# A change to a kernel

A Trainium2 kernel in Tile for eight cores. Each change is traced through the code before it is run; then its result is given, and at the end why.

## The inputs

From the reference program:

~~~python
kernel_name = 'mk_decoder_postln_d1_seqx_r8_d5aff5'
~~~

The reference program's inputs, by name, type and shape, before any split over the cores:

~~~text
x: bfloat16 [64, 64, 256]
ctx_2048: bfloat16 [64, 64, 256]
mask_1xSxS2_ff0: bfloat16 [1, 64, 64]
L0_attn_qkv: bfloat16 [256, 768]
L0_attn_o_proj: bfloat16 [256, 256]
L0_attn_gamma: bfloat16 [256]
L0_attn_beta: bfloat16 [256]
L0_xattn_Wq: bfloat16 [256, 2048]
L0_xattn_bq: bfloat16 [2048]
L0_xattn_Wk: bfloat16 [256, 512]
L0_xattn_bk: bfloat16 [512]
L0_xattn_Wv: bfloat16 [256, 512]
L0_xattn_bv: bfloat16 [512]
L0_xattn_Wo: bfloat16 [2048, 256]
L0_xattn_qn_w: bfloat16 [128]
L0_xattn_kn_w: bfloat16 [128]
L0_ffn_gate_w: bfloat16 [64, 256]
L0_ffn_gu_w: bfloat16 [64, 128, 256]
L0_ffn_dp_w: bfloat16 [64, 256, 64]
L0_ffn_sh_gate_w: bfloat16 [64, 256]
L0_ffn_sh_up_w: bfloat16 [64, 256]
L0_ffn_sh_down_w: bfloat16 [256, 64]
L0_ffn_sh_gate1_w: bfloat16 [1, 256]
~~~

## The kernel

This version passes the check below.

~~~python
import math
from contextlib import ExitStack
import concourse.bass as bass
from concourse import mybir
from concourse.kernels.custom_comms.mesh import tile_mesh_allgather_device
F32 = mybir.dt.float32
BF = mybir.dt.bfloat16
ALU = mybir.AluOpType
AF = mybir.ActivationFunctionType
AX = mybir.AxisListType
GROUPS = [list(range(8))]
SH = ("core_a", "core_b", "hbm")
NT = 4
def input_shard_spec():
    return {
        "x": (SH, None, None),
        "ctx_2048": (SH, None, None),
        "L0_ffn_gu_w": (None, SH, None),
        "L0_ffn_dp_w": (None, SH, None),
    }
def interleave(*gens):
    gens = list(gens)
    while gens:
        for g in list(gens):
            if next(g, "end") == "end":
                gens.remove(g)
def skewed(gens, skew):
    live = dict(enumerate(gens))
    step = 0
    while live:
        for t in list(live):
            if step >= t * skew and next(live[t], "end") == "end":
                del live[t]
        step += 1
def kernel(tc, ins, outs):
    nc = tc.nc
    out = outs[0]
    V, S, G, T = nc.vector, nc.scalar, nc.gpsimd, nc.tensor
    with ExitStack() as st:
        sb = st.enter_context(tc.sbuf_pool(name="const", bufs=1))
        wk = st.enter_context(tc.sbuf_pool(name="work", bufs=2))
        w4 = st.enter_context(tc.sbuf_pool(name="work4", bufs=4))
        w1 = st.enter_context(tc.sbuf_pool(name="work1", bufs=1))
        wb = st.enter_context(tc.sbuf_pool(name="big", bufs=12))
        wm = st.enter_context(tc.sbuf_pool(name="mid", bufs=6))
        psT = st.enter_context(tc.psum_pool(name="psT", bufs=2))
        psA = st.enter_context(tc.psum_pool(name="psA", bufs=5))
        psG = psA
        psO = st.enter_context(tc.psum_pool(name="psO", bufs=1))
        S.preload_act_table_set("natural_log_exp_and_others")
        def load(name, shape, src, eng=None, dt=BF):
            t = sb.tile(shape, dt, name=name)
            (eng or nc.sync).dma_start(out=t[:], in_=src)
            return t
        xf = ins["x"].rearrange("b s h -> (b s) h")
        x_sb = load("x_sb", [128, NT, 256], xf.rearrange("(t p) h -> p t h", p=128))
        rows = sb.tile([6, 128], BF, name="rows")
        S.dma_start(out=rows[0:2, :], in_=ins["L0_attn_gamma"].rearrange("(k p) -> k p", p=128))
        S.dma_start(out=rows[2:4, :], in_=ins["L0_attn_beta"].rearrange("(k p) -> k p", p=128))
        qkv = load("qkv", [128, 2, 768], ins["L0_attn_qkv"].rearrange("(k p) n -> p k n", p=128))
        ctx = load("ctx", [128, NT, 256], ins["ctx_2048"].rearrange("b s h -> (b s) h").rearrange("(t p) h -> p t h", p=128))
        rows2 = sb.tile([4, 128], BF, name="rows2")
        S.dma_start(out=rows2[0:1, :], in_=ins["L0_xattn_qn_w"][:].unsqueeze(0))
        S.dma_start(out=rows2[1:2, :], in_=ins["L0_xattn_kn_w"][:].unsqueeze(0))
        S.dma_start(out=rows2[2:4, :], in_=ins["L0_ffn_sh_gate1_w"].rearrange("o (k p) -> (o k) p", p=128))
        Wk = load("Wk", [128, 2, 512], ins["L0_xattn_Wk"].rearrange("(k p) n -> p k n", p=128))
        brow = sb.tile([128, 3072], BF, name="brow")
        V.memset(brow[:], 0.0)
        G.dma_start(out=brow[0:1, 2048:2560], in_=ins["L0_xattn_bk"][:].unsqueeze(0))
        G.dma_start(out=brow[0:1, 2560:3072], in_=ins["L0_xattn_bv"][:].unsqueeze(0))
        G.dma_start(out=brow[0:1, 0:2048], in_=ins["L0_xattn_bq"][:].unsqueeze(0))
        msk = sb.tile([128, 64], BF, name="msk")
        for i in range(2):
            G.dma_start(out=msk[i * 64:(i + 1) * 64, :], in_=ins["mask_1xSxS2_ff0"][0])
        Wv = load("Wv", [128, 2, 512], ins["L0_xattn_Wv"].rearrange("(k p) n -> p k n", p=128))
        wo1 = load("wo1", [128, 2, 256], ins["L0_attn_o_proj"].rearrange("(k p) n -> p k n", p=128))
        gun = wb.tile([128, 8, 256], BF, name="gun", tag="b")
        dpn = wb.tile([128, 32, 64], BF, name="dpn", tag="b")
        gv = ins["L0_ffn_gu_w"].rearrange("e (q j) h -> j e q h", j=2)
        for j in range(2):
            nc.sync.dma_start(out=gun[j * 64:(j + 1) * 64, :, :], in_=gv[j])
        Wq = w1.tile([128, 2, 2048], BF, name="Wq", tag="wqe")
        nc.sync.dma_start(out=Wq[:], in_=ins["L0_xattn_Wq"].rearrange("(k p) n -> p k n", p=128))
        for j in range(2):
            nc.sync.dma_start(out=dpn[j * 64:(j + 1) * 64, :, :], in_=ins["L0_ffn_dp_w"][:, :, :])
        Wo = load("Wo", [128, 16, 256], ins["L0_xattn_Wo"].rearrange("(k p) n -> p k n", p=128))
        gwn = load("gwn", [64, 256], ins["L0_ffn_gate_w"][:, :])
        shn = sb.tile([128, 256], BF, name="shn")
        nc.sync.dma_start(out=shn[0:64, :], in_=ins["L0_ffn_sh_gate_w"][:, :])
        nc.sync.dma_start(out=shn[64:128, :], in_=ins["L0_ffn_sh_up_w"][:, :])
        shd = load("shd", [128, 2, 64], ins["L0_ffn_sh_down_w"].rearrange("(k p) i -> p k i", k=2))
        ident = sb.tile([128, 128], BF, name="ident")
        G.memset(ident[:], 0.0)
        G.affine_select(out=ident[:], in_=ident[:], compare_op=ALU.not_equal, fill=1.0, base=0,
                        pattern=[[-1, 128]], channel_multiplier=1)
        cm = sb.tile([128, 128], F32, name="cm")
        G.memset(cm[:], 0.0)
        G.affine_select(out=cm[:], in_=cm[:], compare_op=ALU.is_ge, fill=-1e30, base=0,
                        pattern=[[-1, 128]], channel_multiplier=1)
        G.affine_select(out=cm[:, 0:64], in_=cm[:, 0:64], compare_op=ALU.is_ge, fill=-1e30, base=63,
                        pattern=[[0, 64]], channel_multiplier=-1)
        ones = sb.tile([128, 1], BF, name="ones")
        V.memset(ones[:], 1.0)
        orow = sb.tile([128, 128], BF, name="orow")
        V.memset(orow[:], 1.0)
        e5 = sb.tile([128, 1], F32, name="e5")
        V.memset(e5[:], 1e-5)
        e6 = sb.tile([128, 1], F32, name="e6")
        V.memset(e6[:], 1e-6)
        lsc = sb.tile([128, 1], F32, name="lsc")
        V.memset(lsc[:], -0.5 * math.log(128.0))
        def rstd_of(dst, var, eps, scale=1.0, bias2=None):
            S.activation(dst, var, AF.Ln, bias=eps[:], scale=scale)
            if bias2 is None:
                S.activation(dst, dst, AF.Exp, scale=-0.5)
            else:
                S.activation(dst, dst, AF.Exp, scale=-0.5, bias=bias2[:])
        def ln_stats(y):
            stt = w4.tile([128, 6], F32, name="bnst")
            V.bn_stats(out=stt[:], in_=y)
            mv = w4.tile([128, 2], F32, name="bnmv")
            V.bn_aggr(out=mv[:], in_=stt[:])
            rs = w4.tile([128, 1], F32, name="bnrs")
            rstd_of(rs[:], mv[:, 1:2], e5)
            return mv, rs
        def ln_apply(eng, dst, y, mv, rs):
            eng.tensor_scalar(out=dst, in0=y, scalar1=mv[:, 0:1], scalar2=rs[:], op0=ALU.subtract, op1=ALU.mult)
        tpp = psT.tile([128, 6], BF, name="tp")
        T.transpose(tpp[:], rows[:], ident[0:6, 0:6])
        prA = sb.tile([128, 6], F32, name="prA")
        V.tensor_copy(out=prA[:, 0:4], in_=tpp[:, 0:4])
        gam = [prA[:, k:k + 1] for k in range(2)]
        bet = [prA[:, 2 + k:3 + k] for k in range(2)]
        xnT = sb.tile([128, 2, 512], BF, name="xnT")
        for t in range(NT):
            xn = wk.tile([128, 256], BF, name="xn")
            mv, rs = ln_stats(x_sb[:, t, :])
            ln_apply(V, xn[:], x_sb[:, t, :], mv, rs)
            tp = psT.tile([128, 2, 128], BF, name="tp")
            for k in range(2):
                T.transpose(tp[:, k, :], xn[:, k * 128:(k + 1) * 128], ident[:])
            for k in range(2):
                V.tensor_scalar(out=xnT[:, k, t * 128:(t + 1) * 128], in0=tp[:, k, :], scalar1=gam[k],
                                scalar2=bet[k], op0=ALU.mult, op1=ALU.add)
        x2x = wb.tile([128, NT, 256], F32, name="x2x", tag="b")
        G.tensor_tensor(out=x2x[:], in0=x_sb[:], in1=x_sb[:], op=ALU.add)
        qk1 = wb.tile([128, 4, 512], BF, name="qk1", tag="b")
        for m in range(4):
            ps = psA.tile([128, 512], F32, name="mm", tag="mm")
            for k in range(2):
                T.matmul(ps[:], lhsT=qkv[:, k, m * 128:(m + 1) * 128], rhs=xnT[:, k, :], start=k == 0, stop=k == 1)
            S.copy(qk1[:, m, :], ps[:])
        v1 = sb.tile([128, NT, 256], BF, name="v1")
        for t2 in range(2):
            ps = psA.tile([128, 512], F32, name="mm", tag="mm")
            for u in range(2):
                t = t2 * 2 + u
                for k in range(2):
                    T.matmul(ps[:, u * 256:(u + 1) * 256], lhsT=xnT[:, k, t * 128:(t + 1) * 128],
                             rhs=qkv[:, k, 512:768], start=k == 0, stop=k == 1)
            S.copy(v1[:, t2 * 2:t2 * 2 + 2, :].rearrange("p t n -> p (t n)"), ps[:])
        x1f = sb.tile([128, NT, 256], F32, name="x1f")
        x1 = sb.tile([128, NT, 256], BF, name="x1")
        x2 = sb.tile([128, NT, 256], F32, name="x2")
        x2T = sb.tile([128, 2, 512], BF, name="x2T")
        WT = sb.tile([128, 512], BF, name="WT")
        sg = sb.tile([128, NT], F32, name="sg")
        def self_tile(t):
            ts = slice(t * 128, (t + 1) * 128)
            sps = psA.tile([128, 128], F32, name="mm", tag="mm")
            for k in range(2):
                T.matmul(sps[:], lhsT=qk1[:, k, ts], rhs=qk1[:, 2 + k, ts], start=k == 0, stop=k == 1)
            ssb = wk.tile([128, 128], F32, name="ssb")
            V.scalar_tensor_tensor(out=ssb[:], in0=sps[:], scalar=1.0 / 16, in1=cm[:], op0=ALU.mult, op1=ALU.add)
            mx = w4.tile([128, 1], F32, name="mx1")
            V.tensor_reduce(out=mx[:], in_=ssb[:], axis=AX.X, op=ALU.max, negate=True)
            yield
            p1 = wk.tile([128, 128], BF, name="p1")
            sm = w4.tile([128, 1], F32, name="sm1")
            S.activation(p1[:], ssb[:], AF.Exp, bias=mx[:], accum_out=sm[:])
            V.reciprocal(out=sm[:], in_=sm[:])
            tp = psT.tile([128, 128], BF, name="tp")
            T.transpose(tp[:], p1[:], ident[:])
            pT = wk.tile([128, 128], BF, name="pT1")
            V.tensor_copy(out=pT[:], in_=tp[:])
            yield
            aps = psA.tile([128, 2, 128], F32, name="mm", tag="mm")
            for k in range(2):
                T.matmul(aps[:, k, :], lhsT=v1[:, t, k * 128:(k + 1) * 128], rhs=pT[:], start=True, stop=True)
            aT = wk.tile([128, 2, 128], BF, name="aT1")
            S.copy(aT[:], aps[:])
            yield
            ops = psA.tile([128, 256], F32, name="mm", tag="mm")
            for k in range(2):
                T.matmul(ops[:], lhsT=aT[:, k, :], rhs=wo1[:, k, :], start=k == 0, stop=k == 1)
            y = w4.tile([128, 256], F32, name="y")
            V.scalar_tensor_tensor(out=y[:], in0=ops[:], scalar=sm[:], in1=x2x[:, t, :], op0=ALU.mult, op1=ALU.add)
            mv, rs = ln_stats(y[:])
            ln_apply(V, x1[:, t, :], y[:], mv, rs)
            ln_apply(G, x1f[:, t, :], y[:], mv, rs)
            yield
        interleave(*[self_tile(t) for t in range(NT)])
        tpp = psT.tile([128, 4], BF, name="tp")
        T.transpose(tpp[:], rows2[:], ident[0:4, 0:4])
        prB = sb.tile([128, 4], F32, name="prB")
        V.tensor_copy(out=prB[:], in_=tpp[:])
        wqk = sb.tile([128, 1], F32, name="wqk")
        V.tensor_tensor(out=wqk[:], in0=prB[:, 0:1], in1=prB[:, 1:2], op=ALU.mult)
        gul = wb.tile([128, 2, 8, 128], BF, name="gul", tag="b")
        for k in range(2):
            tp = psT.tile([128, 8, 128], BF, name="tp")
            for q in range(8):
                T.transpose(tp[:, q, :], gun[:, q, k * 128:(k + 1) * 128], ident[:])
            S.copy(gul[:, k], tp[:])
        dpl = wb.tile([128, 32, 32], BF, name="dpl", tag="b")
        for j in range(2):
            js = slice(j * 64, (j + 1) * 64)
            G.tensor_copy(out=dpl[js], in_=dpn[js].rearrange("p h (q j) -> p j q h", j=2)[:, j])
        guT = sb.tile([128, 8, 2048], BF, name="guT")
        tile_mesh_allgather_device(tc, guT[:], gul[:].rearrange("p k q e -> p (k q e)"), "R p f -> S p R f",
                                   replica_groups=GROUPS)
        dpT = sb.tile([128, 8, 1024], BF, name="dpT")
        tile_mesh_allgather_device(tc, dpT[:], dpl[:].rearrange("p q h -> p (q h)"), "R p f -> S p R f",
                                   replica_groups=GROUPS)
        guv = guT[:].rearrange("p r (k q e) -> p r k q e", k=2, q=8)
        dpv = dpT[:].rearrange("p r (q h) -> p q r h", q=32)
        ctxT = sb.tile([128, 2, 512], BF, name="ctxT")
        kT = sb.tile([128, 4, 512], BF, name="kT")
        v2 = sb.tile([128, NT, 512], BF, name="v2")
        def kv_tile(t):
            ts = slice(t * 128, (t + 1) * 128)
            tp = psT.tile([128, 2, 128], BF, name="tp")
            for k in range(2):
                T.transpose(tp[:, k, :], ctx[:, t, k * 128:(k + 1) * 128], ident[:])
            V.tensor_copy(out=ctxT[:, :, ts], in_=tp[:])
            yield
            ps = psA.tile([128, 4, 128], F32, name="mm", tag="mm")
            psf = ps[:].rearrange("p k d -> p (k d)")
            T.matmul(psf, lhsT=orow[:], rhs=brow[:, 2048:2560], start=True, stop=False)
            for k in range(2):
                T.matmul(psf, lhsT=ctxT[:, k, ts], rhs=Wk[:, k, :], start=False, stop=k == 1)
            ksq = wk.tile([128, 4, 128], BF, name="ksq")
            S.activation(ksq[:], ps[:], AF.Square)
            kss = w4.tile([128, 4], F32, name="kss")
            V.tensor_reduce(out=kss[:], in_=ksq[:], axis=AX.X, op=ALU.add)
            rstd_of(kss[:], kss[:], e6, 1.0 / 128, lsc)
            kn = wk.tile([128, 4, 128], BF, name="kn")
            V.tensor_tensor(out=kn[:], in0=ps[:], in1=kss[:].unsqueeze(2).to_broadcast([128, 4, 128]), op=ALU.mult)
            yield
            tp = psT.tile([128, 4, 128], BF, name="tp")
            for k in range(4):
                T.transpose(tp[:, k, :], kn[:, k, :], ident[:])
            S.activation(kT[:, :, ts], tp[:], AF.Copy, scale=wqk[:])
            ps = psA.tile([128, 512], F32, name="mm", tag="mm")
            T.matmul(ps[:], lhsT=orow[:], rhs=brow[:, 2560:3072], start=True, stop=False)
            for k in range(2):
                T.matmul(ps[:], lhsT=ctxT[:, k, ts], rhs=Wv[:, k, :], start=False, stop=k == 1)
            S.copy(v2[:, t, :], ps[:])
            yield
        interleave(*[kv_tile(t) for t in range(NT)])
        gwT = sb.tile([128, 2, 65], BF, name="gwT")
        tp = psT.tile([128, 2, 64], BF, name="tp")
        for k in range(2):
            T.transpose(tp[:, k, :], gwn[:, k * 128:(k + 1) * 128], ident[0:64, 0:64])
        V.tensor_copy(out=gwT[:, :, 0:64], in_=tp[:])
        V.tensor_copy(out=gwT[:, :, 64], in_=prB[:, 2:4])
        shT = sb.tile([128, 2, 128], BF, name="shT")
        tp = psT.tile([128, 2, 128], BF, name="tp")
        for k in range(2):
            T.transpose(tp[:, k, :], shn[:, k * 128:(k + 1) * 128], ident[:])
        V.tensor_copy(out=shT[:], in_=tp[:])
        sps = psT.tile([64, 2, 128], BF, name="tp")
        for k in range(2):
            T.transpose(sps[:, k, :], shd[:, k, :], ident[:])
        sdT = sb.tile([64, 2, 128], BF, name="sdT")
        V.tensor_copy(out=sdT[:], in_=sps[:])
        def cross_tile(t):
            tp = psT.tile([128, 2, 128], BF, name="tp")
            for k in range(2):
                T.transpose(tp[:, k, :], x1[:, t, k * 128:(k + 1) * 128], ident[:])
            x1T = wk.tile([128, 2, 128], BF, name="x1T")
            V.tensor_copy(out=x1T[:], in_=tp[:])
            yield
            qT = wb.tile([128, 2, 16, 64], BF, name="qT", tag="b")
            sq = wb.tile([128, 2, 16, 64], BF, name="sq", tag="b")
            for g in range(4):
                ps = psA.tile([128, 4, 128], F32, name="mm", tag="mm")
                for h in range(4):
                    hh = slice((g * 4 + h) * 128, (g * 4 + h + 1) * 128)
                    T.matmul(ps[:, h, :], lhsT=brow[:, hh], rhs=orow[:], start=True, stop=False)
                    for k in range(2):
                        T.matmul(ps[:, h, :], lhsT=Wq[:, k, hh], rhs=x1T[:, k, :], start=False, stop=k == 1)
                qs = qT[:, :, g * 4:(g + 1) * 4, :]
                S.copy(qs.rearrange("p b h s -> p h b s"), ps[:].rearrange("p h (b s) -> p h b s", b=2))
                G.tensor_tensor(out=sq[:, :, g * 4:(g + 1) * 4, :], in0=qs, in1=qs, op=ALU.mult)
                if g % 2:
                    yield
            ss = psA.tile([128, 8, 2], F32, name="mm", tag="mm")
            for j in range(8):
                for b in range(2):
                    T.matmul(ss[:, j, b:b + 1], lhsT=sq[:, b, 2 * j:2 * j + 2, :].rearrange("p h s -> p (h s)"),
                             rhs=ones[:], start=True, stop=True)
            rq = w4.tile([128, 16], F32, name="rq")
            rstd_of(rq[:], ss[:].rearrange("p j b -> p (j b)"), e6, 1.0 / 128)
            yield
            s2 = wb.tile([128, 16, 64], F32, name="s2", tag="b")
            for hf in range(2):
                ps = psA.tile([128, 8, 64], F32, name="mm", tag="mm")
                for jj in range(4):
                    j = hf * 4 + jj
                    for b in range(2):
                        T.matmul(ps[:, jj * 2 + b, :],
                                 lhsT=qT[:, b, 2 * j:2 * j + 2, :].rearrange("p h s -> p (h s)"),
                                 rhs=kT[:, j // 2, t * 128 + b * 64:t * 128 + b * 64 + 64], start=True, stop=True)
                h8 = slice(hf * 8, hf * 8 + 8)
                V.tensor_tensor(out=s2[:, h8, :], in0=ps[:],
                                in1=rq[:, h8].unsqueeze(2).to_broadcast([128, 8, 64]), op=ALU.mult)
                G.tensor_tensor(out=s2[:, h8, :], in0=s2[:, h8, :],
                                in1=msk[:].unsqueeze(1).to_broadcast([128, 8, 64]), op=ALU.add)
            yield
            mx = w4.tile([128, 16], F32, name="mx2")
            p = wm.tile([128, 16, 64], BF, name="p2", tag="m")
            sm = w4.tile([128, 16], F32, name="sm2")
            pT = wm.tile([128, 8, 128], BF, name="pT2", tag="m")
            for hf in range(2):
                h8 = slice(hf * 8, hf * 8 + 8)
                V.tensor_reduce(out=mx[:, h8], in_=s2[:, h8, :], axis=AX.X, op=ALU.max)
                V.tensor_tensor(out=s2[:, h8, :], in0=s2[:, h8, :],
                                in1=mx[:, h8].unsqueeze(2).to_broadcast([128, 8, 64]), op=ALU.subtract)
                S.activation(p[:, h8, :], s2[:, h8, :], AF.Exp)
            yield
            for hf in range(2):
                h8 = slice(hf * 8, hf * 8 + 8)
                V.tensor_reduce(out=sm[:, h8], in_=p[:, h8, :], axis=AX.X, op=ALU.add)
                V.reciprocal(out=sm[:, h8], in_=sm[:, h8])
                G.tensor_tensor(out=p[:, h8, :], in0=p[:, h8, :],
                                in1=sm[:, h8].unsqueeze(2).to_broadcast([128, 8, 64]), op=ALU.mult)
            yield
            for hf in range(2):
                tp = psT.tile([128, 4, 128], BF, name="tp")
                for jj in range(4):
                    j = hf * 4 + jj
                    T.transpose(tp[:, jj, :], p[:, 2 * j:2 * j + 2, :].rearrange("p b e -> p (b e)"), ident[:])
                S.copy(pT[:, hf * 4:hf * 4 + 4, :], tp[:])
            yield
            aT = wb.tile([128, 16, 128], BF, name="aT2", tag="b")
            for kp in range(2):
                pss = [psA.tile([128, 2, 256], F32, name="mm", tag="mm") for b in range(2)]
                for kk in range(2):
                    kv = kp * 2 + kk
                    for b in range(2):
                        T.matmul(pss[b][:, kk, :], lhsT=v2[b * 64:b * 64 + 64, t, kv * 128:(kv + 1) * 128],
                                 rhs=pT[b * 64:b * 64 + 64, 2 * kv:2 * kv + 2, :].rearrange("p j c -> p (j c)"),
                                 start=True, stop=True)
                for b in range(2):
                    o = aT[:, kp * 8:kp * 8 + 8, b * 64:b * 64 + 64]
                    i = pss[b][:].rearrange("p k (h s) -> p (k h) s", s=64)
                    S.copy(o, i)
            yield
            ops = psA.tile([128, 256], F32, name="mm", tag="mm")
            for h in range(16):
                T.matmul(ops[:], lhsT=aT[:, h, :], rhs=Wo[:, h, :], start=h == 0, stop=h == 15)
            y = w4.tile([128, 256], F32, name="y")
            V.tensor_tensor(out=y[:], in0=ops[:], in1=x1f[:, t, :], op=ALU.add)
            mv, rs = ln_stats(y[:])
            x2b = wk.tile([128, 256], BF, name="x2b")
            ln_apply(V, x2b[:], y[:], mv, rs)
            ln_apply(G, x2[:, t, :], y[:], mv, rs)
            yield
            ts = slice(t * 128, (t + 1) * 128)
            tp = psT.tile([128, 2, 128], BF, name="tp")
            for k in range(2):
                T.transpose(tp[:, k, :], x2b[:, k * 128:(k + 1) * 128], ident[:])
            V.tensor_copy(out=x2T[:, :, ts], in_=tp[:])
            lps = psA.tile([128, 65], F32, name="mm", tag="mm")
            for k in range(2):
                T.matmul(lps[:], lhsT=x2T[:, k, ts], rhs=gwT[:, k, :], start=k == 0, stop=k == 1)
            lg = wk.tile([128, 65], F32, name="lg")
            V.tensor_copy(out=lg[:], in_=lps[:])
            yield
            m8 = w4.tile([128, 8], F32, name="m8")
            V.max(out=m8[:], in_=lg[:, 0:64])
            zap = wk.tile([128, 64], F32, name="zap")
            V.match_replace(out=zap[:], in_to_replace=m8[:], in_values=lg[:, 0:64], imm_value=-1e30)
            V.tensor_tensor(out=zap[:], in0=zap[:], in1=lg[:, 0:64], op=ALU.not_equal)
            nm = w4.tile([128, 1], F32, name="nm")
            V.tensor_scalar(out=nm[:], in0=m8[:, 0:1], scalar1=-1.0, scalar2=None, op0=ALU.mult)
            e8 = w4.tile([128, 8], F32, name="e8")
            s8 = w4.tile([128, 1], F32, name="s8")
            S.activation(e8[:], m8[:], AF.Exp, bias=nm[:], accum_out=s8[:])
            V.reciprocal(out=s8[:], in_=s8[:])
            ee = wk.tile([128, 64], F32, name="ee")
            S.activation(ee[:], lg[:, 0:64], AF.Exp, bias=nm[:])
            w = wk.tile([128, 2, 64], BF, name="w")
            for j in range(2):
                V.scalar_tensor_tensor(out=w[:, j, :], in0=ee[:], scalar=s8[:], in1=zap[:], op0=ALU.mult, op1=ALU.mult)
            sgt = sg[:, t:t + 1]
            V.tensor_scalar(out=sgt, in0=lg[:, 64:65], scalar1=-80.0, scalar2=None, op0=ALU.max)
            S.activation(sgt, sgt, AF.Exp, scale=-1.0)
            V.tensor_scalar(out=sgt, in0=sgt, scalar1=1.0, scalar2=None, op0=ALU.add)
            V.reciprocal(out=sgt, in_=sgt)
            yield
            tp = psT.tile([128, 128], BF, name="tp")
            T.transpose(tp[:], w[:].rearrange("p j e -> p (j e)"), ident[:])
            V.tensor_copy(out=WT[:, ts], in_=tp[:])
            yield
        outv = out.rearrange("b s h -> (b s) h").rearrange("(r t p) h -> p r t h", r=8, t=NT)
        def moe_half(hf):
            hs = slice(hf * 256, (hf + 1) * 256)
            gus = psG.tile([64, 2, 256], F32, name="gu", tag="mm")
            for g in range(2):
                for k in range(2):
                    T.matmul(gus[:, g, :], lhsT=shT[:, k, g * 64:(g + 1) * 64], rhs=x2T[:, k, hs],
                             start=k == 0, stop=k == 1)
            ssl = wk.tile([64, 256], BF, name="ssl")
            S.activation(ssl[:], gus[:, 0, :], AF.Silu)
            sit = wk.tile([64, 256], BF, name="sit")
            V.tensor_tensor(out=sit[:], in0=gus[:, 1, :], in1=ssl[:], op=ALU.mult)
            ysh = w1.tile([128, 2, 256], F32, name="ysh")
            ps = psG.tile([128, 2, 256], F32, name="gu", tag="mm")
            for u in range(2):
                T.matmul(ps[:, u, :], lhsT=sit[:, u * 128:(u + 1) * 128], rhs=sdT[:].rearrange("p k h -> p (k h)"),
                         start=True, stop=True)
            for u in range(2):
                V.scalar_tensor_tensor(out=ysh[:, u, :], in0=ps[:, u, :], scalar=sg[:, hf * 2 + u:hf * 2 + u + 1],
                                       in1=x2[:, hf * 2 + u, :], op0=ALU.mult, op1=ALU.add)
            ops = psO.tile([128, 2, 8, 32], F32, name="mo")
            for q in range(32):
                gu = psG.tile([128, 2, 256], F32, name="gu", tag="mm")
                for g in range(2):
                    for k in range(2):
                        T.matmul(gu[:, g, :], lhsT=guv[:, g * 4 + q // 8, k, q % 8, :], rhs=x2T[:, k, hs],
                                 start=k == 0, stop=k == 1)
                sl = w4.tile([128, 256], BF, name="sl")
                S.activation(sl[:], gu[:, 0, :], AF.Silu)
                sw = w4.tile([128, 256], BF, name="sw")
                V.tensor_tensor(out=sw[:], in0=sl[:], in1=WT[:, hs], op=ALU.mult)
                it = w4.tile([128, 256], BF, name="it")
                V.tensor_tensor(out=it[:], in0=gu[:, 1, :], in1=sw[:], op=ALU.mult)
                for u in range(2):
                    T.matmul(ops[:, u], lhsT=it[:, u * 128:(u + 1) * 128], rhs=dpv[:, q],
                             start=q == 0 and u == 0, stop=q == 31, skip_group_check=True)
            ob = w1.tile([128, 2, 256], BF, name=f"ob{hf}")
            for u in range(2):
                y = w4.tile([128, 256], F32, name="y")
                V.tensor_tensor(out=y[:], in0=ops[:, u].rearrange("p r h -> p (r h)"), in1=ysh[:, u, :], op=ALU.add)
                mv, rs = ln_stats(y[:])
                ln_apply(V, ob[:, u, :], y[:], mv, rs)
            every = w1.tile([128, 8, 2, 256], BF, name="every", tag="wqe")
            tile_mesh_allgather_device(tc, every[:].rearrange("p r t h -> p r (t h)"),
                                       ob[:].rearrange("p t h -> p (t h)"), "R p f -> S p R f",
                                       replica_groups=GROUPS)
            for u in range(2):
                nc.sync.dma_start(out=outv[:, :, hf * 2 + u, :], in_=every[:, :, u, :])
        skewed([cross_tile(t) for t in range(NT)], 4)
        for hf in range(2):
            moe_half(hf)
~~~

## The check

Each version is built for the chip and then run in the instruction-level simulator with its race detector on. The run must end, and the outputs must be finite and agree with the reference within bounds. A version can fail by a data race, a semaphore race, a deadlock, NaN or inf, wrong values, a read of memory that it has not written, or a refusal by the build. The simulator fills memory that was never written with NaN and refuses most reads of bytes that still belong to an earlier tile. Tile gives a tile its slot at its first write; tiles of one tag take their slots in the order in which the code first writes them, while other ready work may be reordered; a deadlock over slots is found when the kernel is built.

## Change 1, to the kernel above

~~~diff
--- before.py
+++ after.py
@@ -5,6 +5,7 @@
 from concourse.kernels.custom_comms.mesh import tile_mesh_allgather_device
 F32 = mybir.dt.float32
 BF = mybir.dt.bfloat16
+I32 = mybir.dt.int32
 ALU = mybir.AluOpType
 AF = mybir.ActivationFunctionType
 AX = mybir.AxisListType
@@ -24,7 +25,7 @@
         for g in list(gens):
             if next(g, "end") == "end":
                 gens.remove(g)
-def skewed(gens, skew):
+def lock(*gens, skew=0):
     live = dict(enumerate(gens))
     step = 0
     while live:
@@ -32,6 +33,18 @@
             if step >= t * skew and next(live[t], "end") == "end":
                 del live[t]
         step += 1
+        yield
+def chain(*gens):
+    for g in gens:
+        yield from g
+def run(main, *fillers):
+    for _ in main:
+        for g, n in fillers:
+            for _ in range(n):
+                next(g, None)
+    for g, _ in fillers:
+        for _ in g:
+            pass
 def kernel(tc, ins, outs):
     nc = tc.nc
     out = outs[0]
@@ -44,8 +57,8 @@
         wb = st.enter_context(tc.sbuf_pool(name="big", bufs=12))
         wm = st.enter_context(tc.sbuf_pool(name="mid", bufs=6))
         psT = st.enter_context(tc.psum_pool(name="psT", bufs=2))
-        psA = st.enter_context(tc.psum_pool(name="psA", bufs=5))
-        psG = psA
+        psA = st.enter_context(tc.psum_pool(name="psA", bufs=3))
+        psG = st.enter_context(tc.psum_pool(name="psG", bufs=2))
         psO = st.enter_context(tc.psum_pool(name="psO", bufs=1))
         S.preload_act_table_set("natural_log_exp_and_others")
         def load(name, shape, src, eng=None, dt=BF):
@@ -123,6 +136,19 @@
             rs = w4.tile([128, 1], F32, name="bnrs")
             rstd_of(rs[:], mv[:, 1:2], e5)
             return mv, rs
+        def rsqrt(x, n):
+            xs = w4.tile([128, n], F32, name="nwx")
+            V.tensor_scalar(out=xs[:], in0=x[:], scalar1=-0.5, scalar2=None, op0=ALU.mult)
+            y = w4.tile([128, n], F32, name="nwy")
+            yi = y[:].bitcast(I32)
+            V.tensor_scalar(out=yi, in0=x[:].bitcast(I32), scalar1=1, scalar2=None, op0=ALU.logical_shift_right)
+            V.tensor_scalar(out=yi, in0=yi, scalar1=-1, scalar2=0x5F3759DF, op0=ALU.mult, op1=ALU.add)
+            for _ in range(3):
+                a = w4.tile([128, n], F32, name="nwa")
+                V.tensor_tensor(out=a[:], in0=y[:], in1=y[:], op=ALU.mult)
+                V.tensor_tensor(out=a[:], in0=a[:], in1=xs[:], op=ALU.mult)
+                V.scalar_tensor_tensor(out=y[:], in0=a[:], scalar=1.5, in1=y[:], op0=ALU.add, op1=ALU.mult)
+            return y
         def ln_apply(eng, dst, y, mv, rs):
             eng.tensor_scalar(out=dst, in0=y, scalar1=mv[:, 0:1], scalar2=rs[:], op0=ALU.subtract, op1=ALU.mult)
         tpp = psT.tile([128, 6], BF, name="tp")
@@ -132,33 +158,40 @@
         gam = [prA[:, k:k + 1] for k in range(2)]
         bet = [prA[:, 2 + k:3 + k] for k in range(2)]
         xnT = sb.tile([128, 2, 512], BF, name="xnT")
-        for t in range(NT):
+        x2x = wb.tile([128, NT, 256], F32, name="x2x", tag="b")
+        qk1 = wb.tile([128, 4, 512], BF, name="qk1", tag="b")
+        v1 = sb.tile([128, NT, 256], BF, name="v1")
+        def self_pre(t):
             xn = wk.tile([128, 256], BF, name="xn")
             mv, rs = ln_stats(x_sb[:, t, :])
             ln_apply(V, xn[:], x_sb[:, t, :], mv, rs)
+            G.tensor_tensor(out=x2x[:, t, :], in0=x_sb[:, t, :], in1=x_sb[:, t, :], op=ALU.add)
+            yield
             tp = psT.tile([128, 2, 128], BF, name="tp")
             for k in range(2):
                 T.transpose(tp[:, k, :], xn[:, k * 128:(k + 1) * 128], ident[:])
             for k in range(2):
                 V.tensor_scalar(out=xnT[:, k, t * 128:(t + 1) * 128], in0=tp[:, k, :], scalar1=gam[k],
                                 scalar2=bet[k], op0=ALU.mult, op1=ALU.add)
-        x2x = wb.tile([128, NT, 256], F32, name="x2x", tag="b")
-        G.tensor_tensor(out=x2x[:], in0=x_sb[:], in1=x_sb[:], op=ALU.add)
-        qk1 = wb.tile([128, 4, 512], BF, name="qk1", tag="b")
-        for m in range(4):
-            ps = psA.tile([128, 512], F32, name="mm", tag="mm")
-            for k in range(2):
-                T.matmul(ps[:], lhsT=qkv[:, k, m * 128:(m + 1) * 128], rhs=xnT[:, k, :], start=k == 0, stop=k == 1)
-            S.copy(qk1[:, m, :], ps[:])
-        v1 = sb.tile([128, NT, 256], BF, name="v1")
-        for t2 in range(2):
-            ps = psA.tile([128, 512], F32, name="mm", tag="mm")
+            yield
+        def self_proj(P):
+            cs = slice(P * 256, P * 256 + 256)
+            for m in range(2):
+                ps = psA.tile([128, 2, 256], F32, name="mm", tag="mm")
+                for n in range(2):
+                    for k in range(2):
+                        T.matmul(ps[:, n, :], lhsT=qkv[:, k, (m * 2 + n) * 128:(m * 2 + n + 1) * 128],
+                                 rhs=xnT[:, k, cs], start=k == 0, stop=k == 1)
+                S.copy(qk1[:, 2 * m:2 * m + 2, cs], ps[:])
+            yield
+            ps = psA.tile([128, 2, 256], F32, name="mm", tag="mm")
             for u in range(2):
-                t = t2 * 2 + u
+                t = P * 2 + u
                 for k in range(2):
-                    T.matmul(ps[:, u * 256:(u + 1) * 256], lhsT=xnT[:, k, t * 128:(t + 1) * 128],
+                    T.matmul(ps[:, u, :], lhsT=xnT[:, k, t * 128:(t + 1) * 128],
                              rhs=qkv[:, k, 512:768], start=k == 0, stop=k == 1)
-            S.copy(v1[:, t2 * 2:t2 * 2 + 2, :].rearrange("p t n -> p (t n)"), ps[:])
+            S.copy(v1[:, P * 2:P * 2 + 2, :], ps[:])
+            yield
         x1f = sb.tile([128, NT, 256], F32, name="x1f")
         x1 = sb.tile([128, NT, 256], BF, name="x1")
         x2 = sb.tile([128, NT, 256], F32, name="x2")
@@ -199,29 +232,32 @@
             ln_apply(V, x1[:, t, :], y[:], mv, rs)
             ln_apply(G, x1f[:, t, :], y[:], mv, rs)
             yield
-        interleave(*[self_tile(t) for t in range(NT)])
         tpp = psT.tile([128, 4], BF, name="tp")
         T.transpose(tpp[:], rows2[:], ident[0:4, 0:4])
         prB = sb.tile([128, 4], F32, name="prB")
         V.tensor_copy(out=prB[:], in_=tpp[:])
         wqk = sb.tile([128, 1], F32, name="wqk")
         V.tensor_tensor(out=wqk[:], in0=prB[:, 0:1], in1=prB[:, 1:2], op=ALU.mult)
-        gul = wb.tile([128, 2, 8, 128], BF, name="gul", tag="b")
-        for k in range(2):
-            tp = psT.tile([128, 8, 128], BF, name="tp")
-            for q in range(8):
-                T.transpose(tp[:, q, :], gun[:, q, k * 128:(k + 1) * 128], ident[:])
-            S.copy(gul[:, k], tp[:])
-        dpl = wb.tile([128, 32, 32], BF, name="dpl", tag="b")
-        for j in range(2):
-            js = slice(j * 64, (j + 1) * 64)
-            G.tensor_copy(out=dpl[js], in_=dpn[js].rearrange("p h (q j) -> p j q h", j=2)[:, j])
         guT = sb.tile([128, 8, 2048], BF, name="guT")
-        tile_mesh_allgather_device(tc, guT[:], gul[:].rearrange("p k q e -> p (k q e)"), "R p f -> S p R f",
-                                   replica_groups=GROUPS)
         dpT = sb.tile([128, 8, 1024], BF, name="dpT")
-        tile_mesh_allgather_device(tc, dpT[:], dpl[:].rearrange("p q h -> p (q h)"), "R p f -> S p R f",
-                                   replica_groups=GROUPS)
+        def expert_weights():
+            gul = wb.tile([128, 2, 8, 128], BF, name="gul", tag="b")
+            for k in range(2):
+                for h in range(2):
+                    tp = psT.tile([128, 4, 128], BF, name="tp")
+                    for q in range(4):
+                        T.transpose(tp[:, q, :], gun[:, h * 4 + q, k * 128:(k + 1) * 128], ident[:])
+                    S.copy(gul[:, k, h * 4:h * 4 + 4], tp[:])
+                    yield
+            tile_mesh_allgather_device(tc, guT[:], gul[:].rearrange("p k q e -> p (k q e)"), "R p f -> S p R f",
+                                       replica_groups=GROUPS)
+            dpl = wb.tile([128, 32, 32], BF, name="dpl", tag="b")
+            for j in range(2):
+                js = slice(j * 64, (j + 1) * 64)
+                G.tensor_copy(out=dpl[js], in_=dpn[js].rearrange("p h (q j) -> p j q h", j=2)[:, j])
+            tile_mesh_allgather_device(tc, dpT[:], dpl[:].rearrange("p q h -> p (q h)"), "R p f -> S p R f",
+                                       replica_groups=GROUPS)
+            yield
         guv = guT[:].rearrange("p r (k q e) -> p r k q e", k=2, q=8)
         dpv = dpT[:].rearrange("p r (q h) -> p q r h", q=32)
         ctxT = sb.tile([128, 2, 512], BF, name="ctxT")
@@ -234,7 +270,7 @@
                 T.transpose(tp[:, k, :], ctx[:, t, k * 128:(k + 1) * 128], ident[:])
             V.tensor_copy(out=ctxT[:, :, ts], in_=tp[:])
             yield
-            ps = psA.tile([128, 4, 128], F32, name="mm", tag="mm")
+            ps = psG.tile([128, 4, 128], F32, name="gu", tag="gu")
             psf = ps[:].rearrange("p k d -> p (k d)")
             T.matmul(psf, lhsT=orow[:], rhs=brow[:, 2048:2560], start=True, stop=False)
             for k in range(2):
@@ -251,29 +287,30 @@
             for k in range(4):
                 T.transpose(tp[:, k, :], kn[:, k, :], ident[:])
             S.activation(kT[:, :, ts], tp[:], AF.Copy, scale=wqk[:])
-            ps = psA.tile([128, 512], F32, name="mm", tag="mm")
+            ps = psG.tile([128, 512], F32, name="gu", tag="gu")
             T.matmul(ps[:], lhsT=orow[:], rhs=brow[:, 2560:3072], start=True, stop=False)
             for k in range(2):
                 T.matmul(ps[:], lhsT=ctxT[:, k, ts], rhs=Wv[:, k, :], start=False, stop=k == 1)
             S.copy(v2[:, t, :], ps[:])
             yield
-        interleave(*[kv_tile(t) for t in range(NT)])
         gwT = sb.tile([128, 2, 65], BF, name="gwT")
-        tp = psT.tile([128, 2, 64], BF, name="tp")
-        for k in range(2):
-            T.transpose(tp[:, k, :], gwn[:, k * 128:(k + 1) * 128], ident[0:64, 0:64])
-        V.tensor_copy(out=gwT[:, :, 0:64], in_=tp[:])
-        V.tensor_copy(out=gwT[:, :, 64], in_=prB[:, 2:4])
         shT = sb.tile([128, 2, 128], BF, name="shT")
-        tp = psT.tile([128, 2, 128], BF, name="tp")
-        for k in range(2):
-            T.transpose(tp[:, k, :], shn[:, k * 128:(k + 1) * 128], ident[:])
-        V.tensor_copy(out=shT[:], in_=tp[:])
-        sps = psT.tile([64, 2, 128], BF, name="tp")
-        for k in range(2):
-            T.transpose(sps[:, k, :], shd[:, k, :], ident[:])
         sdT = sb.tile([64, 2, 128], BF, name="sdT")
-        V.tensor_copy(out=sdT[:], in_=sps[:])
+        def small_weights():
+            tp = psT.tile([128, 2, 64], BF, name="tp")
+            for k in range(2):
+                T.transpose(tp[:, k, :], gwn[:, k * 128:(k + 1) * 128], ident[0:64, 0:64])
+            V.tensor_copy(out=gwT[:, :, 0:64], in_=tp[:])
+            V.tensor_copy(out=gwT[:, :, 64], in_=prB[:, 2:4])
+            tp = psT.tile([128, 2, 128], BF, name="tp")
+            for k in range(2):
+                T.transpose(tp[:, k, :], shn[:, k * 128:(k + 1) * 128], ident[:])
+            V.tensor_copy(out=shT[:], in_=tp[:])
+            sps = psT.tile([64, 2, 128], BF, name="tp")
+            for k in range(2):
+                T.transpose(sps[:, k, :], shd[:, k, :], ident[:])
+            V.tensor_copy(out=sdT[:], in_=sps[:])
+            yield
         def cross_tile(t):
             tp = psT.tile([128, 2, 128], BF, name="tp")
             for k in range(2):
@@ -405,34 +442,53 @@
             V.tensor_copy(out=WT[:, ts], in_=tp[:])
             yield
         outv = out.rearrange("b s h -> (b s) h").rearrange("(r t p) h -> p r t h", r=8, t=NT)
-        def moe_half(hf):
+        grp = {"kind": None, "prev": [], "cur": []}
+        def act(kind, *a, **kw):
+            i = S.activation(*a, **kw).ins
+            if kind != grp["kind"]:
+                grp["kind"], grp["prev"], grp["cur"] = kind, grp["cur"], []
+            grp["cur"].append(i)
+            for p in grp["prev"]:
+                tc.add_manual_dep(i, p.name, mybir.DependencyInfo(mybir.DependencyClass.NoSync,
+                                                                  mybir.DependencyReason.DATA), reason="act table group")
+        halves = [{}, {}]
+        def gu_tile(hf, n, shape=(128, 2, 256)):
+            if hf and n % 5 > 1:
+                return psA.tile(list(shape), F32, name="gu", tag="mm")
+            return psG.tile(list(shape), F32, name="gu", tag="gu")
+        def moe_shared(hf):
             hs = slice(hf * 256, (hf + 1) * 256)
-            gus = psG.tile([64, 2, 256], F32, name="gu", tag="mm")
+            gus = psG.tile([64, 2, 256], F32, name="gu", tag="gu")
             for g in range(2):
                 for k in range(2):
                     T.matmul(gus[:, g, :], lhsT=shT[:, k, g * 64:(g + 1) * 64], rhs=x2T[:, k, hs],
                              start=k == 0, stop=k == 1)
             ssl = wk.tile([64, 256], BF, name="ssl")
-            S.activation(ssl[:], gus[:, 0, :], AF.Silu)
+            act("S", ssl[:], gus[:, 0, :], AF.Silu)
             sit = wk.tile([64, 256], BF, name="sit")
             V.tensor_tensor(out=sit[:], in0=gus[:, 1, :], in1=ssl[:], op=ALU.mult)
-            ysh = w1.tile([128, 2, 256], F32, name="ysh")
-            ps = psG.tile([128, 2, 256], F32, name="gu", tag="mm")
+            ysh = w1.tile([128, 2, 256], F32, name=f"ysh{hf}")
+            ps = psG.tile([128, 2, 256], F32, name="gu", tag="gu")
             for u in range(2):
                 T.matmul(ps[:, u, :], lhsT=sit[:, u * 128:(u + 1) * 128], rhs=sdT[:].rearrange("p k h -> p (k h)"),
                          start=True, stop=True)
             for u in range(2):
                 V.scalar_tensor_tensor(out=ysh[:, u, :], in0=ps[:, u, :], scalar=sg[:, hf * 2 + u:hf * 2 + u + 1],
                                        in1=x2[:, hf * 2 + u, :], op0=ALU.mult, op1=ALU.add)
+            halves[hf]["ysh"] = ysh
+            yield
+        def moe_experts(hf):
+            hs = slice(hf * 256, (hf + 1) * 256)
             ops = psO.tile([128, 2, 8, 32], F32, name="mo")
+            halves[hf]["ops"] = ops
             for q in range(32):
-                gu = psG.tile([128, 2, 256], F32, name="gu", tag="mm")
+                gu = gu_tile(hf, q)
                 for g in range(2):
                     for k in range(2):
                         T.matmul(gu[:, g, :], lhsT=guv[:, g * 4 + q // 8, k, q % 8, :], rhs=x2T[:, k, hs],
                                  start=k == 0, stop=k == 1)
                 sl = w4.tile([128, 256], BF, name="sl")
-                S.activation(sl[:], gu[:, 0, :], AF.Silu)
+                act("S", sl[:], gu[:, 0, :], AF.Silu)
                 sw = w4.tile([128, 256], BF, name="sw")
                 V.tensor_tensor(out=sw[:], in0=sl[:], in1=WT[:, hs], op=ALU.mult)
                 it = w4.tile([128, 256], BF, name="it")
@@ -440,18 +496,54 @@
                 for u in range(2):
                     T.matmul(ops[:, u], lhsT=it[:, u * 128:(u + 1) * 128], rhs=dpv[:, q],
                              start=q == 0 and u == 0, stop=q == 31, skip_group_check=True)
+                yield
+        def moe_out(hf):
+            ops, ysh = halves[hf]["ops"], halves[hf]["ysh"]
             ob = w1.tile([128, 2, 256], BF, name=f"ob{hf}")
+            ys = []
+            var = w4.tile([128, 2], F32, name="fvar")
             for u in range(2):
                 y = w4.tile([128, 256], F32, name="y")
                 V.tensor_tensor(out=y[:], in0=ops[:, u].rearrange("p r h -> p (r h)"), in1=ysh[:, u, :], op=ALU.add)
-                mv, rs = ln_stats(y[:])
-                ln_apply(V, ob[:, u, :], y[:], mv, rs)
+                stt = w4.tile([128, 6], F32, name="bnst")
+                V.bn_stats(out=stt[:], in_=y[:])
+                mv = w4.tile([128, 2], F32, name="bnmv")
+                V.bn_aggr(out=mv[:], in_=stt[:])
+                V.tensor_scalar(out=var[:, u:u + 1], in0=mv[:, 1:2], scalar1=1e-5, scalar2=None, op0=ALU.add)
+                ys.append((y, mv))
+            rs = rsqrt(var, 2)
+            for u in range(2):
+                y, mv = ys[u]
+                ln_apply(V, ob[:, u, :], y[:], mv, rs[:, u:u + 1])
             every = w1.tile([128, 8, 2, 256], BF, name="every", tag="wqe")
             tile_mesh_allgather_device(tc, every[:].rearrange("p r t h -> p r (t h)"),
                                        ob[:].rearrange("p t h -> p (t h)"), "R p f -> S p R f",
                                        replica_groups=GROUPS)
             for u in range(2):
                 nc.sync.dma_start(out=outv[:, :, hf * 2 + u, :], in_=every[:, :, u, :])
-        skewed([cross_tile(t) for t in range(NT)], 4)
-        for hf in range(2):
-            moe_half(hf)
+            yield
+        pairs = [(0, 1), (2, 3)]
+        def front(P):
+            a, b = pairs[P]
+            yield from lock(self_pre(a), self_pre(b))
+            yield from self_proj(P)
+            yield from lock(self_tile(a), self_tile(b))
+        def kvs(P):
+            a, b = pairs[P]
+            yield from lock(kv_tile(a), kv_tile(b))
+        run(front(0), (chain(kvs(0), expert_weights()), 1))
+        run(lock(cross_tile(0), cross_tile(1), skew=1), (chain(front(1), kvs(1), small_weights()), 1))
+        cross1 = lock(cross_tile(2), cross_tile(3), skew=1)
+        moe0 = chain(moe_shared(0), moe_experts(0))
+        run(cross1, (moe0, 3))
+        for _ in chain(moe_shared(1)):
+            pass
+        m1 = moe_experts(1)
+        for _ in range(2):
+            next(m1)
+        for _ in moe_out(0):
+            pass
+        for _ in m1:
+            pass
+        for _ in moe_out(1):
+            pass
~~~

### Trace

1. The hunks in order.
 - `I32` is added. `skewed` becomes the generator `lock(*gens, skew=0)`, and `chain` and `run` are added.
 - PSUM: `psA` drops from 5 to 3 banks, and `psG` becomes its own pool of 2 under tag "gu".
 - `rsqrt(x, n)` is new: tags nwx, nwy, nwa in `w4`, with int32 bitcasts.
 - The pre-norm, QKV and `x2x` code becomes `self_pre` and `self_proj`, working on column pairs of 256.
 - `interleave` of `self_tile` goes. The gather of expert weights becomes `expert_weights`, with `tp` as [128,4,128].
 - `kv_tile` takes its two `ps` tiles from `psG`. Its `interleave` call goes.
 - The writes of `gwT`, `shT` and `sdT` move into the generator `small_weights`.
 - `act` and `grp` are added. `moe_half` splits into `moe_shared`, `moe_experts` and `moe_out`, with `ysh{hf}` per half and a `fvar` tile.
 - The driver at the end calls `run` three times and then drains the MoE generators by hand.

2. PSUM banks. 2 (psT) + 3 (psA) + 2 (psG) + 1 (psO) = 8 banks of 2 KiB, the full count. The largest new tile, [128,2,256] F32, is 2048 bytes, one bank. This closes.

3. SBUF growth: `ysh` gains 2048 bytes; four new `w4` tags of 32 bytes times 4 add 512. In bytes per partition: const 107936, big 12 × 4096 = 49152, mid 6 × 2048 = 12288, work 2 × 7200 = 14400, work4 4 × 3200 = 12800, work1 8192 + 4096 + 2048 = 14336. The sum is 210912, against 224 − 16 = about 208 KiB, which the Trainium skill's SBUF page gives as usable. It fits, with about 1,900 bytes left.

4. `rsqrt`. Does the seed survive VectorE arithmetic? The shift is a bit operation and exact. `-1 * yi + 0x5F3759DF` runs in fp32, as the VectorE page states, so a result near 1.6e9 is rounded to about 128 units. That is a relative change of the seed near 1e-5. Three steps of `y = (1.5 - 0.5·x·y²)·y` then converge. Operands are all in SBUF at 4 bytes. Numerically sound.

5. `act`. Only kind "S" is ever passed, so `grp["prev"]` becomes the empty `cur` at the first call and stays empty. No manual dependency is ever added, and so no cycle comes from it.

6. `psO` with one slot. `for _ in range(2): next(m1)` emits q = 0 and 1 of half 1, whose matmuls first write the second `mo` tile, before `moe_out(0)` reads the first. Can this lock up? The release of the first tile needs only the VectorE adds of `moe_out(0)`, which need `ops`, `ysh0` and two `y` slots. None depends on half 1's blocked matmuls; the two `it` tiles held fit in 4 slots, and other ready work may be reordered past the blocked write. No cycle appears.

7. `ysh0` and `ysh1`. `moe_shared(1)` writes before `moe_out(0)` reads. The names differ, and the `load` helper shows that `name` separates tiles with the same variable `t` in a one-slot pool. Two slots, no clash.

8. Tag "b", 12 slots. gun, dpn, x2x, qk1, gul and dpl take 6. Cross tiles 0 and 1 take qT, sq, s2, aT each, 8 more. The first `run` drains `expert_weights`, so gun, dpn, gul and dpl are released by work already emitted. The 13th and 14th find slots.

9. First `run`: `front(0)` with `kvs(0)` and `expert_weights`. `kv_tile` reads `wqk` and `brow`, both written earlier in the trace. `self_tile` reads `qk1[:, k, ts]` for t = 0, 1, and `self_proj(0)` has written columns 0:256 before. In order.

10. Moved writers. `gwT` is now written only in `small_weights`. It is read in `cross_tile`: `T.matmul(lps[:], lhsT=x2T[:, k, ts], rhs=gwT[:, k, :], ...)`. Is the writer emitted before that reader? The second call is `run(lock(cross_tile(0), cross_tile(1), skew=1), (chain(front(1), kvs(1), small_weights()), 1))`, so one filler step follows each main step.

11. Filler steps. `lock` yields once more after the step in which its generators end.
 - `lock(self_pre(2), self_pre(3))`: 2 yields each, so 3 steps.
 - `self_proj(1)`: 2 steps, in total 5.
 - `lock(self_tile(2), self_tile(3))`: 4 yields each, so 5 steps, in total 10.
 - `kvs(1)`: 3 yields each, so 4 steps, in total 14.
 - `small_weights` runs on the 15th filler call.

12. Main steps. In `cross_tile` the yields before `lps` are: after `x1T` (1), after g = 1 and g = 3 (3), after `rq` (4), after `s2` (5), after the Exp (6), after `sm` (7), after `pT` (8), after `aT` (9), after `x2b` (10). So `lps` belongs to segment 11. `cross_tile(0)` starts at step 0 and runs segment 11 at step 10, after 10 filler calls. `cross_tile(1)`, with skew 1, runs it at step 11, after 11 filler calls.

13. At the 10th filler call the chain has only finished `lock(self_tile(2), self_tile(3))`; `kvs(1)` has not begun. The first `lps` matmul reading `gwT` is therefore traced 5 filler calls before any write to `gwT`, and the second 4 calls before. Dependencies are drawn from the access history in trace order, so the read finds no writer to wait for, and the later write would at best be ordered after the read. Could an earlier write under the name exist? `gwT = sb.tile([128, 2, 65], BF, name="gwT")` only names the tile; the two copies into it both sit in `small_weights`. None exists.

14. The other moved tiles. `shT` and `sdT` are read in `moe_shared(0)`, inside the third `run`; the second `run` drains its fillers first. Those are written in time. `kT` and `v2` for tiles 2 and 3 are likewise complete before `cross1`.

15. Weighing. The order in which `gwT` is read before it is written follows from counting Python generator steps, and is the same on every schedule. The tight SBUF sum and the single `psO` slot close. The forecast is a read of never-written memory at the router-logits matmul of cross tile 0; NaN downstream would only be its consequence.

Verdict before the run: it reads memory that it has not written, or goes out of bounds (chance of passing: 3 in 100).

### Result

The version read memory that it had not written, or went out of bounds.

~~~text
concourse.bass_interp.WorkerFailure: Worker process crashed during simulation: 1 (exit code 1), 2 (exit code 1), 3 (exit code 1), 4 (exit code 1), 5 (exit code 1), 6 (exit code 1), 7 (exit code 1), 8 (exit code 1)
Worker 1 raised RuntimeError: Attempt to read data for sbuf tensor gwT_217 (id: 48) accessed memory that's uninitialized
(The other workers' errors are in this exception's `raised`, and on stderr.)
~~~

## Trying a fix

Steps 10 to 13 found it: the message's uninitialized sbuf tensor `gwT_217` (id: 48), reported by worker 1, is the `gwT` of step 10. A repair must put `small_weights` ahead of the first `lps`; the head of the same filler chain does so and keeps the overlap.

~~~diff
--- before.py
+++ after.py
@@ -533,5 +533,5 @@
             yield from lock(kv_tile(a), kv_tile(b))
         run(front(0), (chain(kvs(0), expert_weights()), 1))
-        run(lock(cross_tile(0), cross_tile(1), skew=1), (chain(front(1), kvs(1), small_weights()), 1))
+        run(lock(cross_tile(0), cross_tile(1), skew=1), (chain(small_weights(), front(1), kvs(1)), 1))
         cross1 = lock(cross_tile(2), cross_tile(3), skew=1)
         moe0 = chain(moe_shared(0), moe_experts(0))
~~~

`small_weights` now runs at the first filler call, ten main steps before the first `lps`, and its inputs `prB`, `gwn`, `shn` and `shd` are written earlier. `front(1)` and `kvs(1)` slip by one call but are drained before `cross1` reads them. No tile is added, and the three `psT` tiles are each consumed within the step. What remains is a fault that the crash hid, in the half-split MoE or `rsqrt`; both traced clean, so passing is likely. Chance of passing: 91 in 100.

The patched version passed the check.

The pass confirms that the missing early write of `gwT` was the only fault the check meets; the patched version was not run on a chip. The patch cures it by trace order alone: the read of `gwT` now finds its writers and waits for them. `small_weights` stays a filler, so nothing of the change is given up. Leaving the copies into `gwT` inline, where they stood before, would also mend it. `rsqrt` and the split MoE halves were tested only together.

## Why change 1 failed

The deciding rule is Tile's: a read depends only on writers already traced. Before the change the copies into `gwT` stood in line, ahead of the call that starts the cross tiles, so every reader found them.

A chip would be harmed, though not run: nothing would make the matmul wait, so router logits for tiles 0 and 1 would come from whatever SBUF held.

The trace in hindsight. The trace reached the real cause. Steps 10 to 13 decided it, and their counts hold. The 15th advance of the filler follows the 15th and last yield of the main lock, just before the drain.

Step 4 is false in one figure: "a result near 1.6e9". That is the constant, 1597463007. With `var` at least 1e-5 the result is at most about 1.13e9; its fp32 spacing is 128 or 64, and the conclusion holds.

The byte total 210912 in step 3 recounts. The patched version keeps the same pools, `psO` slot and tag "b" tiles, so its pass settles the open fits and lock-up doubts of steps 2, 3, 6 and 8. No second fault showed.

To carry over. When inline writes move into a generator used as filler, count the advances up to the first reader and up to the write. A tile's write must be traced before its first read; a write left to the filler's last advance, or to the drain after it, can come too late.
